# A change to a kernel

A Trainium2 kernel in raw Bass. Each change is traced through the code before it is run; then its result is given, and at the end why.

## The inputs

The reference program's inputs, by name, type and shape:

~~~text
x: float32 [1, 384, 384, 128]
L0_conv_norm_a: float32 [128]
L0_conv_norm_b: float32 [128]
L0_conv_Wl: float32 [128, 128]
L0_conv_bl: float32 [128]
L0_conv_Wr: float32 [128, 128]
L0_conv_br: float32 [128]
L0_conv_Wlg: float32 [128, 128]
L0_conv_blg: float32 [128]
L0_conv_Wrg: float32 [128, 128]
L0_conv_brg: float32 [128]
L0_conv_Wog: float32 [128, 128]
L0_conv_bog: float32 [128]
L0_conv_on_a: float32 [128]
L0_conv_on_b: float32 [128]
L0_conv_Wo: float32 [128, 128]
L0_conv_bo: float32 [128]
L0_ffn_gate_w: float32 [64, 128]
L0_ffn_gate_b: float32 [64]
L0_ffn_weight1: float32 [64, 129, 512]
L0_ffn_weight2: float32 [64, 513, 128]
~~~

## The kernel

This version passes the check below. Parts that the changes do not touch are left out, as marked.

~~~python
import math
from contextlib import ExitStack
import numpy as np
import concourse.bass as bass
from concourse import mybir
FP32 = mybir.dt.float32
BF16 = mybir.dt.bfloat16
F32R = mybir.dt.float32r
U32 = mybir.dt.uint32
I32 = mybir.dt.int32
ALU = mybir.AluOpType
ACT = mybir.ActivationFunctionType
AXX = mybir.AxisListType.X
P = 128
CHUNK = 512
TILES = CHUNK // P
CENTRED = 5
TOP = 8
PARTS = 3
P_BITS = 7
TILE_BITS = 3
STEP_BITS = P_BITS + TILE_BITS
EPS_CONV_IN = 1e-6
EPS = 1e-5
def shifted(i, b, k):
    return i + (b + k) // 2, (b + k) % 2
def in_range(i, b, k, steps):
    return not isinstance(i, int) or 0 <= 2 * i + b + k < steps
def mark(per_step, step, k):
    return per_step * (step + 2) + k
def chunk_mark(per_chunk, chunk, k):
    return per_chunk * (chunk + 4) + k
def settle(engine, tick):
    engine.sem_inc(tick, 1)
def pairs(engine, steps, body, drain=0, cuts=(), lead=2):
    first, last = lead, steps // 2 - 2
    for i in range(first):
        body(i)
    edges = [first + (last - first) * n // (len(cuts) + 1) for n in range(len(cuts) + 2)]
    for n in range(len(cuts) + 1):
        if edges[n] < edges[n + 1]:
            with engine.Fori(edges[n], edges[n + 1]) as i:
                body(i)
        if n < len(cuts):
            cuts[n]()
    for i in range(last, steps // 2 + drain):
        body(i)
def quads(engine, steps, body, drain=0):
    last = steps // 4 - 1
    body(0)
    with engine.Fori(1, last) as j:
        body(j)
    for j in range(last, steps // 4 + drain):
        body(j)
def shifted4(j, r, k):
    return j + (r + k) // 4, (r + k) % 4
def in_range4(j, r, k, steps):
    return not isinstance(j, int) or 0 <= 4 * j + r + k < steps
def halves_of(j, r):
    return 2 * j + r // 2, r % 2
def build(nc, x, norm_a, norm_b, Wl, bl, Wr, br, Wlg, blg, Wrg, brg, Wog, bog, on_a, on_b, Wo, bo,
          gate_w, gate_b, weight1, weight2, out):
    STEPS, DIM = x.shape[0], x.shape[3]
    EXPERTS, _, HIDDEN = weight1.shape
    TOKENS = STEPS * 2 * CHUNK
    GRID = math.isqrt(TOKENS)
    assert GRID * GRID == TOKENS
    NT = GRID // P
    HC = HIDDEN // P
    PICKS = TOP * EXPERTS
    GROUPS = PICKS // P
    BAND = 32
    BANDS = P // BAND
    SIDE = EXPERTS // BANDS
    WGROUP = 2 * BANDS
    WLOADS = EXPERTS // WGROUP
    KR = 2 * PARTS * PARTS
    out_rows = out.rearrange("s p t d -> (s p t) d")
    left_d = nc.dram_tensor("left_d", (DIM, TOKENS), FP32, kind="Internal").ap()
    right_d = nc.dram_tensor("right_d", (DIM, TOKENS), FP32, kind="Internal").ap()
    gate_d = nc.dram_tensor("gate_d", (DIM, TOKENS), FP32, kind="Internal").ap()
    mixed_d = nc.dram_tensor("mixed_d", (DIM, TOKENS), FP32, kind="Internal").ap()
    stat_d = nc.dram_tensor("stat_d", (2 * PARTS, TOKENS), BF16, kind="Internal").ap()
    picks_d = nc.dram_tensor("picks_d", (TOP, EXPERTS), FP32, kind="Internal").ap()
    with ExitStack() as ctx:
        def sb(name, shape, dt=FP32):
            return ctx.enter_context(nc.sbuf_tensor(name, shape, dt))
        def sem(name):
            return ctx.enter_context(nc.semaphore(name))
        W1_WORDS = EXPERTS * HIDDEN
        arena = sb("arena", [P, W1_WORDS])
        used = [0]
        def carve(pattern, **dims):
            size = int(np.prod(list(dims.values())))
            view = arena[:, used[0]:used[0] + size].rearrange(f"p ({pattern}) -> p {pattern}", **dims)
            used[0] += size
            return view
# ... lines 98 to 116 left out
        assert used[0] <= W1_WORDS
        w1_sb = arena[:, :].rearrange("p (j g n) -> p j g n", j=SIDE, g=BANDS)
        w2_in_w1 = arena[:, :].rearrange("p (j g c n) -> p j g c n", j=SIDE, g=BANDS, c=HC)
        late_arena = arena[:, W1_WORDS - 8 * CHUNK:].rearrange("p (k b h n) -> p k b h n", k=2, b=2, h=2)
        gated = late_arena[:, 0]
        summed = late_arena[:, 1].rearrange("p b h (c d) -> p b h c d", c=TILES)
        with ExitStack() as stage1_ctx:
            def early(name, shape, dt=FP32):
                return stage1_ctx.enter_context(nc.sbuf_tensor(name, shape, dt))
# ... lines 126 to 128 left out
        HI, LO = range(2)
        with ExitStack() as stage2_ctx:
            lr_parts = [stage2_ctx.enter_context(nc.sbuf_tensor(f"{name}_parts", [P, 2, 2, NT, GRID], F32R))
                        for name in ("left", "right")]
        LEFT, RIGHT = range(2)
        work = sb("work", [P, 2 * WGROUP * HIDDEN])
        tail_used = [WGROUP * HIDDEN]
        def tail(size):
            tail_used[0] += size
            assert tail_used[0] <= 2 * WGROUP * HIDDEN
            return work[:, tail_used[0] - size:tail_used[0]]
# ... lines 140 to 142 left out
        ys = wv[:, 3].rearrange("p b h (c d) -> p b h c d", c=TILES)
        w2_in_work = work[:, 0:WGROUP * HIDDEN].rearrange("p (j g c n) -> p j g c n", j=2, g=BANDS, c=HC)
        yt = sb("yt", [P, 2, 2, CHUNK])
        expo = sb("expo", [P, CHUNK])
        statrow = sb("statrow", [P, 4, 2, CHUNK], BF16)
        CANDS = STEPS * TOP
        WINDOWS = SIDE * BAND
        late = sb("late", [P, max(4 * CANDS, 2 * BANDS * WINDOWS) + max(CANDS, PICKS)])
        rstd_tok = late[:, 0:CANDS]
        cand = late[:, CANDS:2 * CANDS].rearrange("p (s k) -> p s k", k=TOP)
        cidx = late[:, 2 * CANDS:3 * CANDS].rearrange("p (s k) -> p s k", k=TOP)
        place = late[:, 3 * CANDS:4 * CANDS]
        base = late[:, 4 * CANDS:5 * CANDS].rearrange("p (s k) -> p s k", k=TOP)
        junk = late[:, max(4 * CANDS, 2 * BANDS * WINDOWS):]
        csum = sb("csum", [P, STEPS])
        wo_sb = sb("wo_sb", [P, DIM])
        cols = sb("cols", [P, 9])
        A_COL, B_COL, BLG, BL, BRG, BR, BOG, ONA = range(8)
# ... lines 161 to 171 left out
        MEAN, SQUARES = 1, 2
        def mean_of(b, t):
            return bn[:, b, t // 2, t % 2, MEAN:MEAN + 1]
        def over_tiles(v):
            return v.rearrange("p (q t) -> p q t", t=2)
        def two_tiles(v):
            return v.rearrange("p t d -> p d t")
        def six(v):
            return v.rearrange("p t k -> p (t k)")
# ... lines 181 to 222 left out
        def windows(words):
            return words.rearrange("p (g w) -> p g w", g=BANDS)
        def diagonal(w):
            return w[:, :, 0:(SIDE - 1) * (BAND + 1) + 1:BAND + 1]
        win1 = windows(yt[:, :, :, :].rearrange("p b h n -> p (b h n)"))
        win2_words = (arena[:, W1_WORDS - 2 * BANDS * WINDOWS:], late[:, 0:2 * BANDS * WINDOWS])
        win2 = [windows(win2_words[c // 2][:, c % 2 * BANDS * WINDOWS:(c % 2 + 1) * BANDS * WINDOWS]) for c in range(HC)]
        pick_row = sb("pick_row", [P, 2, TOP])
        b1_row = tail(HIDDEN)
# ... lines 232 to 236 left out
        banks = ctx.enter_context(nc.psum_tensor("banks", [P, 8, CHUNK], FP32))
        ps = [banks[:, n] for n in range(8)]
        HT_BANK = (3, 4, 6, 7)
# ... lines 240 to 279 left out
        s_rtc = sem("s_rtc")
        s_oin = [sem(f"s_oin{b}") for b in range(2)]
        s_x3 = [sem(f"s_x3{b}") for b in range(2)]
        s_sin = [sem(f"s_sin{r}") for r in range(4)]
        s_rc = sem("s_rc")
        s_c3 = sem("s_c3")
        s_w3 = sem("s_w3")
        s_g3 = sem("s_g3")
        s_z3 = sem("s_z3")
        s_r3 = sem("s_r3")
        s_zr = sem("s_zr")
        s_ra = sem("s_ra")
        s_v3 = sem("s_v3")
        s_n3 = sem("s_n3")
        s_y3 = sem("s_y3")
        s_t3 = sem("s_t3")
        s_p3 = sem("s_p3")
        s_l3 = sem("s_l3")
        s_m3 = sem("s_m3")
        s_k3 = sem("s_k3")
        s_e3 = sem("s_e3")
        s_q3 = sem("s_q3")
        s_ost = [sem(f"s_ost{b}") for b in range(2)]
        s_w1 = sem("s_w1")
        s_w2 = [sem(f"s_w2{n}") for n in range(WLOADS)]
        s_b1 = sem("s_b1")
        s_pack = sem("s_pack")
        s_hi = sem("s_hi")
        s_nm = sem("s_nm")
        s_we = sem("s_we")
        s_pick = sem("s_pick")
        s_rows = sem("s_rows")
        s_pst = sem("s_pst")
        s_all = sem("s_all")
        s_ri = sem("s_ri")
        s_gat = sem("s_gat")
        s_gvar = sem("s_gvar")
        s_gr = sem("s_gr")
        s_yg = sem("s_yg")
        s_pool = sem("s_pool")
        s_pl = sem("s_pl")
        s_h1 = sem("s_h1")
        s_pre = sem("s_pre")
        s_hid = sem("s_hid")
        s_ht = sem("s_ht")
        s_win = sem("s_win")
        s_clear = sem("s_clear")
# ... lines 327 to 332 left out
        def by_channel(t, h=None):
            return t.rearrange("c (s n) -> c s n", n=2 * CHUNK)
# ... lines 335 to 342 left out
        N_CONST = 5 + 1 + 8 + 1
        N_CONST2 = 3 * PARTS + 2 + BANDS
        N_POOL0 = 17
        block = ctx.enter_context(nc.Block())
        @block.sync
        def _(sp):
            def load_x(i, b):
                sp.wait_ge(s_xhat, mark(1, 2 * i + b - 2, 1))
                sp.wait_ge(s_xhp, mark(1, 2 * i + b - 2, 1))
                sp.dma_start(xin[:, b], x[2 * i + b]).then_inc(s_xin[b], 16)
# ... lines 353 to 369 left out
            sp.wait_ge(s_pool0, N_POOL0)
            for g in range(BANDS):
                sp.dma_start(b2_row[BAND * g:BAND * g + SIDE, :], weight2[SIDE * g:SIDE * (g + 1), HIDDEN, :]).then_inc(s_const2, 16)
            def stage1(i):
                for b in range(2):
                    s = 2 * i + b
                    if in_range(i, b, 4, STEPS):
                        load_x(*shifted(i, b, 4))
                    sp.wait_ge(s_prod, mark(4, s, 3))
                    sp.dma_start(left_w[:, s, :], left_sb[:, b]).then_inc(s_lst[b], 16)
                    sp.wait_ge(s_prod, mark(4, s, 4))
                    sp.dma_start(right_w[:, s, :], right_sb[:, b]).then_inc(s_rst[b], 16)
                    sp.wait_ge(s_sig, mark(6, s, 6))
                    sp.dma_start(gate_w_d[:, s, :], gate_sb[:, b]).then_inc(s_gst[b], 16)
            pairs(sp, STEPS, stage1)
            for b in range(2):
                sp.wait_ge(s_lst[b], 16 * (STEPS // 2))
                sp.wait_ge(s_rst[b], 16 * (STEPS // 2))
            def load_channel(i, b):
                sp.wait_ge(s_lo2, mark(2, 2 * i + b - 2, 2))
                sp.dma_start(rch[:, b], right_r[2 * i + b]).then_inc(s_right[b], 16)
                sp.dma_start(lch[:, b], left_r[2 * i + b]).then_inc(s_left[b], 16)
            def stage2(i):
                for b in range(2):
                    if in_range(i, b, 2, DIM):
                        load_channel(*shifted(i, b, 2))
                    if in_range(i, b, -1, DIM):
                        store_mixed(*shifted(i, b, -1))
            def store_mixed(i, b):
                sp.wait_ge(s_ev, mark(2, 2 * i + b, 1))
                sp.dma_start(mixed_w[2 * i + b], mix[:, b]).then_inc(s_mst[b], 16)
            load_channel(0, 0)
            load_channel(0, 1)
            pairs(sp, DIM, stage2, drain=1)
            for b in range(2):
                sp.wait_ge(s_mst[b], 16 * (DIM // 2))
                sp.wait_ge(s_gst[b], 16 * (STEPS // 2))
            def load_mixed(i, b):
                s = 2 * i + b
                sp.wait_ge(s_g3, mark(2, s - 2, 2))
                sp.dma_start(ot[:, b], mixed_r[s]).then_inc(s_oin[b], 16)
                sp.dma_start(gt[:, b], gate_r[s]).then_inc(s_oin[b], 16)
            def load_parts(j, r):
                s = 4 * j + r
                if not isinstance(j, int) or j > 0:
                    sp.wait_ge(s_z3, mark(2, s - 4, 2))
                settle(sp, s_tick_sp)
                sp.dma_start(statrow[0:KR, r], stat_r[s].broadcast_to([PARTS, 2 * PARTS, 2 * CHUNK])).then_inc(s_sin[r], 16)
            def load_x3(i, b):
                sp.dma_start(wv[:, 2, b].rearrange("p h (c d) -> p (h c) d", c=TILES), x[2 * i + b]).then_inc(s_x3[b], 16)
            def store_result(i, b):
                s = 2 * i + b
                sp.wait_ge(s_r3, mark(1, s, 1))
                sp.wait_ge(s_ra, mark(1, s, 1))
                settle(sp, s_tick_sp)
                sp.dma_start(out[s], late_arena[:, 1, b].rearrange("p h (c d) -> p (h c) d", c=TILES)).then_inc(s_ost[b], 16)
            def stage3(j):
                for r in range(4):
                    if in_range4(j, r, 3, STEPS):
                        load_parts(*shifted4(j, r, 3))
                    if in_range4(j, r, 2, STEPS):
                        load_mixed(*halves_of(*shifted4(j, r, 2)))
                    if in_range4(j, r, -1, STEPS):
                        store_result(*halves_of(*shifted4(j, r, -1)))
                    if in_range4(j, r, 1, STEPS):
                        load_x3(*halves_of(*shifted4(j, r, 1)))
# ... lines 436 to 443 left out
            for r in range(3):
                load_parts(0, r)
            quads(sp, STEPS, stage3, drain=1)
            w2_view = weight2[:, 0:HIDDEN, :].rearrange("(g j) (p c) n -> j p g (c n)", g=BANDS, c=HC)
            def load_w2(n):
                for j in range(2):
                    dst = w2_in_work[:, j] if n < 1 else w2_in_w1[:, 2 * n - 2 + j]
                    sp.dma_start(dst.rearrange("p g c n -> p g (c n)"), w2_view[2 * n + j]).then_inc(s_w2[n], 16)
            for b in range(2):
                sp.wait_ge(s_ost[b], 16 * (STEPS // 2))
            sp.wait_ge(s_t3, mark(2, STEPS - 1, 2))
            sp.wait_ge(s_clear, 1)
            for g in range(BANDS):
                sp.dma_start(b1_row[BAND * g:BAND * g + SIDE, :], weight1[SIDE * g:SIDE * (g + 1), DIM, :]).then_inc(s_b1, 16)
            load_w2(0)
            sp.wait_ge(s_pack, 1)
            sp.dma_start(pack_hi[:, :], pack[EXPERTS:2 * EXPERTS, :]).then_inc(s_hi, 16)
            sp.wait_ge(s_pick, 1)
            for hh in range(2):
                for kind in range(2):
                    sp.dma_start(rowpick[EXPERTS * hh:EXPERTS * (hh + 1), kind, :],
                                 pick[:, kind, hh:TOP:2],
                                 allow_slow_non_contiguous=True).then_inc(s_rows, 16)
            sp.dma_start(picks_d.rearrange("k e -> e k"), pick[:, 0, :],
                         allow_slow_non_contiguous=True).then_inc(s_pst, 16)
            sp.wait_ge(s_pst, 16)
            sp.dma_start(allpick[:, :], picks_d.rearrange("(o k) e -> o (k e)", o=1).broadcast_to([P, PICKS])).then_inc(s_all, 16)
            for g in range(BANDS):
                sp.dma_start(pick_row[BAND * g:BAND * g + SIDE, :, :], pick[SIDE * g:SIDE * (g + 1), :, :]).then_inc(s_prow, 16)
            for n in range(1, WLOADS):
                sp.wait_ge(s_h1, n + 1)
                load_w2(n)
        @block.gpsimd
        def _(pool):
            made = [0]
            def alone(instruction):
                made[0] += 1
                instruction.then_inc(s_pool0, 1)
                pool.wait_ge(s_pool0, made[0])
            alone(nc.gpsimd.memset(ident[:, :], 0.0))
            alone(nc.gpsimd.memset(sel[:, :], 0.0))
            alone(nc.gpsimd.memset(mhalf[:, :], -0.5))
            alone(nc.gpsimd.memset(half_off[0:EXPERTS, :], 0.0))
            alone(nc.gpsimd.memset(half_off[EXPERTS:P, :], float(CHUNK)))
            alone(nc.gpsimd.memset(exact[:, 1, :], 0.0))
            alone(nc.gpsimd.memset(rowsign[:, :], 1.0))
            alone(nc.gpsimd.memset(b2_row[:, :], 0.0))
            alone(nc.gpsimd.memset(pick_row[:, :, :], -1.0))
            alone(nc.gpsimd.memset(statrow[:, :, :, :], 0.0))
            alone(nc.gpsimd.memset(coef[:, :, :], 0.0))
            alone(nc.gpsimd.affine_select(out=ident[:, :], in_=ident[:, :], compare_op=ALU.not_equal, fill=1.0,
                                          base=0, pattern=[[-1, P]], channel_multiplier=1))
            for shift in (0, EXPERTS):
                alone(nc.gpsimd.affine_select(out=sel[:, :], in_=sel[:, :], compare_op=ALU.not_equal, fill=1.0,
# ... lines 498 to 504 left out
            def rstd(i, b):
                pool.wait_ge(s_var, mark(1, 2 * i + b, 1))
                nc.gpsimd.tensor_tensor(rs[:, b], vv[:, b], mhalf[:, 0:2 * TILES], ALU.pow).then_inc(s_rstd, 1)
            def centre_rest(i, b):
                pool.wait_ge(s_rstd, mark(1, 2 * i + b, 1))
                pool.wait_ge(s_xt, mark(2, 2 * i + b - 2, 2))
                settle(pool, s_tick_pool)
                for t in range(CENTRED, 2 * TILES):
                    last = nc.gpsimd.tensor_scalar(xhat[:, b, t], xin[:, b, t], mean_of(b, t),
                                                   rs[:, b, t:t + 1], ALU.subtract, ALU.mult)
                last.then_inc(s_xhp, 1)
            def low_half(i, b, c):
                pool.wait_ge(s_xn, chunk_mark(1, 2 * (2 * i + b) + c, 1))
                nc.gpsimd.tensor_tensor(x_parts[:, LO, b, c], xn[:, b, c], x_parts[:, HI, b, c], ALU.subtract).then_inc(s_lo, 1)
            def stage1(i):
                for b in range(2):
                    if in_range(i, b, 2, STEPS):
                        centre_rest(*shifted(i, b, 2))
                    if in_range(i, b, 1, STEPS):
                        low_half(*shifted(i, b, 1), 0)
                    if in_range(i, b, 3, STEPS):
                        rstd(*shifted(i, b, 3))
                    if in_range(i, b, 1, STEPS):
                        low_half(*shifted(i, b, 1), 1)
# ... lines 529 to 534 left out
            low_half(0, 0, 1)
            pairs(pool, STEPS, stage1)
            pool.wait_ge(s_setup, 3)
            for a in range(PARTS):
                pool.dma_start(coef[2 * PARTS * a:2 * PARTS * (a + 1), :, :], exact_p[:, a]).then_inc(s_coef, 16)
            def columns(i, b):
                s = 2 * i + b
                pool.wait_ge(s_r3, mark(1, s - 2, 1))
                pool.wait_ge(s_zr, mark(1, s - 2, 1))
                nc.gpsimd.tensor_copy(rcol[:, b], rstd_tok[:, bass.ds(s * 2 * TILES, 2 * TILES)]).then_inc(s_rc, 1)
            def gate(i, b):
                for h in range(2):
                    pool.wait_ge(s_w3, mark(2, 2 * i + b, h + 1))
                    nc.gpsimd.tensor_tensor(gated[:, b, h], gated[:, b, h], gt[:, b, h], ALU.mult).then_inc(s_g3, 1)
            def residual_rest(i, b):
                pool.wait_ge(s_x3[b], 16 * (i + 1))
                pool.wait_ge(s_zr, mark(1, 2 * i + b, 1))
                half = late_arena[:, 1, b, 1]
                nc.gpsimd.tensor_tensor(half, half, wv[:, 2, b, 1], ALU.add).then_inc(s_ra, 1)
            def negate_max(i, b):
                pool.wait_ge(s_e3, mark(1, 2 * i + b - 2, 1))
                pool.wait_ge(s_m3, mark(2, 2 * i + b, 1))
                settle(pool, s_tick_pool)
                nc.gpsimd.tensor_scalar(negmax[:, b], mx[:, b, 0:1], -1.0, 0.0, ALU.mult, ALU.add).then_inc(s_k3, 1)
            def keep(i):
                pool.wait_ge(s_m3, mark(2, 2 * i + 1, 2))
                nc.gpsimd.tensor_copy(cand[:, bass.ds(2 * i, 2), :], mx[:, :, :])
                nc.gpsimd.tensor_copy(cidx[:, bass.ds(2 * i, 2), :], ix[:, :, :]).then_inc(s_q3, 1)
            def scales(i, b):
                s = 2 * i + b
                pool.wait_ge(s_v3, mark(1, s, 1))
                pool.wait_ge(s_y3, mark(2, s - 2, 2))
                nc.gpsimd.tensor_tensor(rs[:, b], vv[:, b], mhalf[:, 0:2 * TILES], ALU.pow).then_inc(s_n3, 1)
            def stage3(i):
                for b in range(2):
                    if in_range(i, b, 1, STEPS):
                        columns(*shifted(i, b, 1))
                        gate(*shifted(i, b, 1))
                    if in_range(i, b, -4, STEPS):
                        negate_max(*shifted(i, b, -4))
                        if b:
                            keep(i - 2)
                    if in_range(i, b, -1, STEPS):
                        scales(*shifted(i, b, -1))
                    if in_range(i, b, 0, STEPS):
                        residual_rest(i, b)
            pool.wait_ge(s_rtc, NT * NT)
            columns(0, 0)
            gate(0, 0)
            pairs(pool, STEPS, stage3, drain=2)
            for b in range(2):
                pool.wait_ge(s_ost[b], 16 * (STEPS // 2))
            pool.wait_ge(s_t3, mark(2, STEPS - 1, 2))
            nc.gpsimd.memset(b1_row, 0.0).then_inc(s_clear, 1)
            alone(nc.gpsimd.memset(earlier, 1.0))
            alone(nc.gpsimd.affine_select(out=earlier, in_=earlier, compare_op=ALU.is_gt, fill=0.0,
                                          base=PICKS - P, pattern=[[-1, 2 * PICKS - P]], channel_multiplier=1))
            pool.wait_ge(s_l3, mark(2, STEPS - 1, 2))
            nc.gpsimd.memset(yt[:, :, :, :], 0.0).then_inc(s_clear, 1)
            pool.wait_ge(s_ri, 1)
            for g in range(GROUPS):
                pool.indirect_dma_start(xg[:, g, :], None, out_rows, bass.IndirectOffsetOnAxis(rowidx[:, g:g + 1], 0)).then_inc(s_gat, 16)
            nc.gpsimd.memset(win2_words[1], 0.0).then_inc(s_clear, 1)
            pool.wait_ge(s_gvar, 1)
            nc.gpsimd.tensor_tensor(rs[:, 0, 0:GROUPS], vv[:, 0, 0:GROUPS], mhalf[:, 0:GROUPS], ALU.pow).then_inc(s_gr, 1)
            pool.wait_ge(s_h1, 1)
            nc.gpsimd.memset(win2_words[0], 0.0).then_inc(s_clear, 1)
            pool.wait_ge(s_new, GROUPS)
            for g in range(GROUPS):
                pool.indirect_dma_start(out_rows, bass.IndirectOffsetOnAxis(scatidx[:, g:g + 1], 0), yg[:, g, :], None,
                                        bounds_check=TOKENS - 1, oob_is_err=False).then_inc(s_scat, 16)
            pool.wait_ge(s_scat, 16 * GROUPS)
        @block.scalar
        def _(act):
            act.sem_inc(s_xn, 2 * 2)
            act.sem_inc(s_sig, 2 * 6)
            act.sem_inc(s_ev, 2 * 2)
            act.sem_inc(s_hi2, 2 * 2)
            act.sem_inc(s_y3, 2 * 2)
            act.sem_inc(s_zr, 2)
            act.sem_inc(s_p3, 2 * 2)
            act.sem_inc(s_e3, 2)
            act.wait_ge(s_const, 16 * N_CONST)
            def scaled(i, b, c):
                n = 2 * (2 * i + b) + c
                act.wait_ge(s_xt, chunk_mark(1, n, 1))
                act.wait_ge(s_lo, chunk_mark(1, n - 4, 1))
                act.wait_ge(s_proj, chunk_mark(5, n - 4, 5))
                for dst in (xn[:, b, c], x_parts[:, HI, b, c]):
                    last = nc.scalar.activation(dst, ps[c][:, :], ACT.Identity, bias=cols[:, B_COL:B_COL + 1],
                                                scale=cols[:, A_COL:A_COL + 1])
                last.then_inc(s_xn, 1)
# ... lines 627 to 643 left out
            scaled(0, 0, 1)
            pairs(act, STEPS, stage1)
            def high_halves(i, b):
                act.wait_ge(s_right[b], 16 * (i + 1))
                act.wait_ge(s_mix, mark(1, 2 * i + b - 2, 1))
                nc.scalar.copy(lr_parts[RIGHT][:, HI, b], rch[:, b]).then_inc(s_hi2, 1)
                act.wait_ge(s_left[b], 16 * (i + 1))
                nc.scalar.copy(lr_parts[LEFT][:, HI, b], lch[:, b]).then_inc(s_hi2, 1)
            def stage2(i):
                for b in range(2):
                    if in_range(i, b, 1, DIM):
                        high_halves(*shifted(i, b, 1))
                    if in_range(i, b, -1, DIM):
                        evacuate(*shifted(i, b, -1))
            def evacuate(i, b):
                d = 2 * i + b
                act.wait_ge(s_mst[b], 16 * i)
                act.wait_ge(s_acc, mark(1, d - 2, 1))
                act.wait_ge(s_mix, mark(1, d, 1))
                mixed = banks[:, NT * b:NT * (b + 1), 0:GRID]
                nc.scalar.activation(mix[:, b], mixed, ACT.Copy, scale=1.0 / GRID).then_inc(s_ev, 1)
                nc.scalar.activation(mixsq[:, b], mixed, ACT.Square, scale=1.0 / GRID).then_inc(s_ev, 1)
            high_halves(0, 0)
            pairs(act, DIM, stage2, drain=1)
            for t in range(NT):
                act.wait_ge(s_mom, t + 1)
                nc.scalar.activation(rstd_map[:, t], sum2[:, t], ACT.Sqrt).then_inc(s_sq, 1)
            rstd_grid = rstd_tok.rearrange("p (i c) -> p i c", c=NT)
            for t in range(NT):
                for c in range(NT):
                    n = t * NT + c
                    act.wait_ge(s_rtp, n + 1)
                    nc.scalar.copy(rstd_grid[:, t * P:(t + 1) * P, c], ps[n % 2][:, 0:P]).then_inc(s_rtc, 1)
            act.wait_ge(s_mix, mark(1, DIM - 1, 1))
            act.wait_ge(s_acc, mark(1, DIM - 1, 1))
            act.wait_ge(s_stst, 16 * 2 * PARTS)
            act.wait_ge(s_rtp, NT * NT)
            for b in range(2):
                act.wait_ge(s_mst[b], 16 * (DIM // 2))
                act.wait_ge(s_gst[b], 16 * (STEPS // 2))
                act.wait_ge(s_lst[b], 16 * (STEPS // 2))
                act.wait_ge(s_rst[b], 16 * (STEPS // 2))
            w1_view = weight1[:, 0:DIM, :].rearrange("(g j) p n -> j p g n", g=BANDS)
            def load_w1(n):
                j, first = n // 2, BANDS // 2 * (n % 2)
                some = slice(first, first + BANDS // 2)
                act.dma_start(w1_sb[:, j, some], w1_view[j, :, some]).then_inc(s_w1, 16)
            def exponentials(i, b):
                s = 2 * i + b
                act.wait_ge(s_m3, mark(2, s, 2))
                act.wait_ge(s_k3, mark(1, s, 1))
                act.wait_ge(s_e3, mark(1, s - 1, 1))
                nc.scalar.activation(expo[:, :], ps[6 + b][:, :], ACT.Exp, bias=negmax[:, b],
                                     accum_out=csum[:, bass.ds(s, 1)]).then_inc(s_e3, 1)
            def scale_rest(i, b):
                s = 2 * i + b
                act.wait_ge(s_rc, mark(1, s, 1))
                act.wait_ge(s_ost[b], 16 * i)
                act.wait_ge(s_y3, mark(2, s - 2, 2))
                act.wait_ge(s_z3, mark(2, s, 2))
                for c in range(TILES):
                    last = nc.scalar.activation(summed[:, b, 1, c], ps[3][:, c * P:(c + 1) * P], ACT.Copy,
                                                scale=rcol[:, b, TILES + c:TILES + c + 1])
                last.then_inc(s_zr, 1)
            def copy_transposed(i, b):
                s = 2 * i + b
                act.wait_ge(s_l3, mark(2, s - 2, 2))
                for h in range(2):
                    act.wait_ge(s_t3, mark(2, s, h + 1))
                    nc.scalar.copy(yt[:, b, h], ps[4 + h][:, :]).then_inc(s_p3, 1)
            def normalise(i, b):
                s = 2 * i + b
                act.wait_ge(s_n3, mark(1, s, 1))
                act.wait_ge(s_t3, mark(2, s - 2, 2))
                for h in range(2):
                    for c in range(TILES):
                        k = TILES * h + c
                        last = nc.scalar.activation(ys[:, b, h, c], summed[:, b, h, c], ACT.Copy, scale=rs[:, b, k:k + 1])
                    last.then_inc(s_y3, 1)
            def stage3(i):
                for b in range(2):
                    if in_range(i, b, 0, STEPS):
                        scale_rest(i, b)
                    if in_range(i, b, -4, STEPS):
                        exponentials(*shifted(i, b, -4))
                    if in_range(i, b, -1, STEPS):
                        normalise(*shifted(i, b, -1))
                    if in_range(i, b, -2, STEPS):
                        copy_transposed(*shifted(i, b, -2))
            cuts = [lambda n=n: load_w1(n) for n in range(4 * (WLOADS - 1))]
            pairs(act, STEPS, stage3, drain=2, cuts=cuts)
            act.wait_ge(s_z3, mark(2, STEPS - 1, 2))
            for b in range(2):
                act.wait_ge(s_ost[b], 16 * (STEPS // 2))
            for n in range(4 * (WLOADS - 1), 4 * WLOADS):
                load_w1(n)
            act.wait_ge(s_nm, 1)
            nc.scalar.activation(wexp[:, :], cand[:, :, 0], ACT.Exp, bias=negm[:, :]).then_inc(s_we, 1)
            act.wait_ge(s_nm, 2)
            nc.scalar.activation(zscale[:, :], both[:, 0, 0:2 * TOP:TOP], ACT.Exp, bias=negbest[:, :]).then_inc(s_we, 1)
            nc.scalar.activation(pick[:, 1, :], best[:, :], ACT.Exp, bias=negbest[:, :]).then_inc(s_we, 1)
            act.wait_ge(s_pre, 1)
            nc.scalar.activation(hid, hid, ACT.Gelu).then_inc(s_hid, 1)
        @block.vector
        def _(dve):
            chain = [0]
            def link(instruction):
                chain[0] += 1
                instruction.then_inc(s_dve, 1)
                dve.wait_ge(s_dve, chain[0])
            for s_, n in ((s_bn, 1), (s_var, 1), (s_xhat, 1), (s_prod, 4), (s_acc, 1),
                          (s_w3, 2), (s_r3, 1), (s_v3, 1), (s_m3, 2)):
                dve.sem_inc(s_, 2 * n)
            for s_, n in ((s_lo2, 2), (s_rstd, 1), (s_xhp, 1), (s_lo, 2), (s_rc, 1), (s_g3, 2), (s_ra, 1), (s_n3, 1), (s_k3, 1), (s_q3, 1)):
                dve.sem_inc(s_, 2 * n)
            def statistics(i, b):
                s = 2 * i + b
                dve.wait_ge(s_xin[b], 16 * (i + 1))
                dve.wait_ge(s_xhp, mark(1, s - 2, 1))
                settle(dve, s_tick_dve)
                for q in range(TILES):
                    last = nc.vector.bn_stats(six(bn[:, b, q]), two_tiles(xin[:, b, 2 * q:2 * q + 2]))
                last.then_inc(s_bn, 1)
                dve.wait_ge(s_bn, mark(1, s, 1))
                nc.vector.tensor_scalar(over_tiles(vv[:, b]), bn[:, b, :, :, SQUARES], (1.0 + EPS) / DIM, EPS_CONV_IN * EPS,
                                        ALU.mult, ALU.add).then_inc(s_var, 1)
            def centre(i, b):
                dve.wait_ge(s_rstd, mark(1, 2 * i + b, 1))
                dve.wait_ge(s_xt, mark(2, 2 * i + b - 2, 2))
                for t in range(CENTRED):
                    last = nc.vector.tensor_scalar(xhat[:, b, t], xin[:, b, t], mean_of(b, t),
                                                   rs[:, b, t:t + 1], ALU.subtract, ALU.mult)
                last.then_inc(s_xhat, 1)
            def product(i, b, c, side):
                n = 2 * (2 * i + b) + c
                stored, bank, col, sig, dst = ((s_lst, 3, BL, sig_l, left_sb), (s_rst, 5, BR, sig_r, right_sb))[side]
                dve.wait_ge(stored[b], 16 * i)
                dve.wait_ge(s_sig, chunk_mark(3, n, side + 1))
                dve.wait_ge(s_proj, chunk_mark(5, n, 2 * side + 2))
                nc.vector.scalar_tensor_tensor(out=dst[:, b, CHUNK * c:CHUNK * (c + 1)], in0=ps[bank][:, :],
                                               scalar=cols[:, col:col + 1], in1=sig[:, c], op0=ALU.add,
                                               op1=ALU.mult).then_inc(s_prod, 1)
            def stage1(i):
                for b in range(2):
                    if in_range(i, b, 2, STEPS):
                        centre(*shifted(i, b, 2))
                    product(i, b, 0, 0)
                    product(i, b, 0, 1)
                    if in_range(i, b, 3, STEPS):
                        statistics(*shifted(i, b, 3))
                    product(i, b, 1, 0)
                    product(i, b, 1, 1)
# ... lines 796 to 809 left out
            nc.vector.memset(sum2[:, :, :], 0.0)
            pairs(dve, STEPS, stage1)
            dve.wait_ge(s_const2, 16 * N_CONST2)
            dve.wait_ge(s_pool0, N_POOL0)
# ... lines 814 to 820 left out
            def low_halves(i, b):
                for n, (side, whole) in enumerate(((RIGHT, rch), (LEFT, lch))):
                    dve.wait_ge(s_hi2, mark(2, 2 * i + b, n + 1))
                    parts = lr_parts[side]
                    nc.vector.tensor_tensor(parts[:, LO, b], whole[:, b], parts[:, HI, b], ALU.subtract).then_inc(s_lo2, 1)
            def moments(i, b):
                d = 2 * i + b
                dve.wait_ge(s_ev, mark(2, d, 1))
                dve.wait_ge(s_acc, mark(1, d - 1, 1))
                nc.vector.tensor_tensor(sum1[:, :, :], sum1[:, :, :], mix[:, b], ALU.add)
                dve.wait_ge(s_ev, mark(2, d, 2))
                nc.vector.tensor_tensor(sum2[:, :, :], sum2[:, :, :], mixsq[:, b], ALU.add).then_inc(s_acc, 1)
            def stage2(i):
                for b in range(2):
                    if in_range(i, b, 1, DIM):
                        low_halves(*shifted(i, b, 1))
                    if in_range(i, b, -1, DIM):
                        moments(*shifted(i, b, -1))
            low_halves(0, 0)
            pairs(dve, DIM, stage2, drain=1)
            dve.wait_ge(s_acc, mark(1, DIM - 1, 1))
            link(nc.vector.tensor_scalar(sum1[:, :, :], sum1[:, :, :], 1.0 / DIM, None, ALU.mult))
# ... lines 843 to 845 left out
            for t in range(NT):
                nc.vector.tensor_scalar(sum2[:, t], sum2[:, t], 0.0, EPS, ALU.max, ALU.add).then_inc(s_mom, 1)
            def split3(value, first):
                link(nc.vector.tensor_copy(split[:, first], value))
                link(nc.vector.tensor_tensor(value, value, split[:, first], ALU.subtract))
                link(nc.vector.tensor_copy(split[:, first + 1], value))
                link(nc.vector.tensor_tensor(value, value, split[:, first + 1], ALU.subtract))
                link(nc.vector.tensor_copy(split[:, first + 2], value))
            split3(sum1, 0)
            nc.vector.engine_nop().then_inc(s_split, 1)
# ... lines 856 to 865 left out
            def weighted(i, b):
                for h in range(2):
                    dve.wait_ge(s_oin[b], 32 * (i + 1))
                    dve.wait_ge(s_c3, mark(2, 2 * i + b, h + 1))
                    dve.wait_ge(s_z3, mark(2, 2 * i + b - 2, h + 1))
                    nc.vector.scalar_tensor_tensor(out=gated[:, b, h], in0=ot[:, b, h], scalar=cols[:, ONA:ONA + 1],
                                                   in1=ps[h][:, :], op0=ALU.mult, op1=ALU.add).then_inc(s_w3, 1)
            def residual(i, b):
                s = 2 * i + b
                dve.wait_ge(s_rc, mark(1, s, 1))
                dve.wait_ge(s_x3[b], 16 * (i + 1))
                dve.wait_ge(s_ost[b], 16 * i)
                dve.wait_ge(s_y3, mark(2, s - 2, 2))
                dve.wait_ge(s_z3, mark(2, s, 1))
                for c in range(TILES):
                    last = nc.vector.scalar_tensor_tensor(out=summed[:, b, 0, c], in0=ps[2][:, c * P:(c + 1) * P],
                                                          scalar=rcol[:, b, c:c + 1], in1=xs[:, b, 0, c],
                                                          op0=ALU.mult, op1=ALU.add)
                last.then_inc(s_r3, 1)
            def statistics3(i, b, h):
                summed_by = (s_r3, s_ra)[h]
                dve.wait_ge(summed_by, mark(1, 2 * i + b, 1))
                for q in range(TILES // 2):
                    last = nc.vector.bn_stats(six(bn[:, b, TILES // 2 * h + q]), two_tiles(summed[:, b, h, 2 * q:2 * q + 2]))
                if h:
                    last.then_inc(s_bn, 1)
            def moments3(i, b):
                s = 2 * i + b
                dve.wait_ge(s_bn, mark(1, STEPS + s, 1))
                dve.wait_ge(s_n3, mark(1, s - 2, 1))
                settle(dve, s_tick_dve)
                nc.vector.tensor_scalar(over_tiles(vv[:, b]), bn[:, b, :, :, SQUARES], 1.0 / DIM, EPS,
                                        ALU.mult, ALU.add).then_inc(s_v3, 1)
            def best_values(i, b):
                s = 2 * i + b
                dve.wait_ge(s_l3, mark(2, s, 2))
                dve.wait_ge(s_q3, 2 + i)
                dve.wait_ge(s_k3, mark(1, s - 2, 1))
                settle(dve, s_tick_dve)
                nc.vector.max(mx[:, b], ps[6 + b][:, :]).then_inc(s_m3, 1)
            def best_places(i, b):
                s = 2 * i + b
                dve.wait_ge(s_m3, mark(2, s, 1))
                settle(dve, s_tick_dve)
                nc.vector.max_index(ix[:, b], mx[:, b], ps[6 + b][:, :]).then_inc(s_m3, 1)
            def stage3(i):
                for b in range(2):
                    if in_range(i, b, 1, STEPS):
                        weighted(*shifted(i, b, 1))
                    if in_range(i, b, -1, STEPS):
                        statistics3(*shifted(i, b, -1), 0)
                        statistics3(*shifted(i, b, -1), 1)
                        moments3(*shifted(i, b, -1))
                    if in_range(i, b, 0, STEPS):
                        residual(i, b)
                    if in_range(i, b, -3, STEPS):
                        best_values(*shifted(i, b, -3))
                        best_places(*shifted(i, b, -3))
            weighted(0, 0)
            pairs(dve, STEPS, stage3, drain=2)
            dve.wait_ge(s_q3, 2 + STEPS // 2)
            dve.wait_ge(s_e3, mark(1, STEPS - 1, 1))
# ... lines 928 to 949 left out
            def each(v):
                return v.rearrange("p (o k) -> p o k", o=1)
            def of(v):
                return v.rearrange("p (k o) -> p k o", o=1)
# ... lines 954 to 996 left out
            dve.wait_ge(s_clear, 2)
            nc.vector.tensor_copy(diagonal(win1), ps[0][:, 0:EXPERTS].rearrange("p (g j) -> p g j", g=BANDS)).then_inc(s_pl, 1)
            dve.wait_ge(s_all, 16)
            dve.wait_ge(s_pool0, N_POOL0 + 2)
# ... lines 1001 to 1007 left out
            nc.vector.tensor_copy(scatidx[:, :], scatf[:, :])
            dve.wait_ge(s_prow, 16 * BANDS)
            for k in range(TOP):
                dst = wt if k == 0 else wtk
                link(nc.vector.tensor_scalar(dst[:, :], allpick[:, :], pick_row[:, 0, k:k + 1], pick_row[:, 1, k:k + 1],
                                             ALU.is_equal, ALU.mult))
                if k:
                    link(nc.vector.tensor_tensor(wt[:, :], wt[:, :], wtk[:, :], ALU.add))
            dve.wait_ge(s_b1, 16 * BANDS)
            dve.wait_ge(s_h1, WLOADS)
            nc.vector.tensor_tensor(hid, b1_row, ps[2][:, :], ALU.add).then_inc(s_pre, 1)
            dve.wait_ge(s_clear, 4)
            for c in range(HC):
                dve.wait_ge(s_ht, c + 1)
                nc.vector.tensor_copy(diagonal(win2[c]), ps[HT_BANK[c]][:, 0:P].rearrange(
                    "p (g w) -> p g w", g=BANDS)[:, :, 0:SIDE]).then_inc(s_win, 1)
            dve.wait_ge(s_h2, 1)
            nc.vector.tensor_tensor(eo[:, :], b2_row[:, :], ps[1][:, 0:DIM], ALU.add).then_inc(s_eo, 1)
# ... lines 1026 to 1029 left out
        def _(pe):
            for s_, n in ((s_xt, 2), (s_proj, 10), (s_mix, 1), (s_c3, 2), (s_z3, 2), (s_t3, 2), (s_l3, 2)):
                pe.sem_inc(s_, 2 * n)
            TERMS = ((LO, HI), (HI, LO), (HI, HI))
            def transposes(i, b, c):
                s, n = 2 * i + b, 2 * (2 * i + b) + c
                pe.wait_ge(s_xhat, mark(1, s, 1))
                if c:
                    pe.wait_ge(s_xhp, mark(1, s, 1))
                pe.wait_ge(s_xn, chunk_mark(1, n - 2, 1))
                for t in range(TILES):
                    last = nc.tensor.transpose(ps[c][:, t * P:(t + 1) * P], xhat[:, b, TILES * c + t], ident[:, :])
                last.then_inc(s_xt, 1)
            def projections(i, b, c):
                n = 2 * (2 * i + b) + c
                pe.wait_ge(s_lo, chunk_mark(1, n, 1))
                free = ((s_sig, 3, 1), (s_prod, 2, 1), (s_sig, 3, 2), (s_prod, 2, 2), (s_sig, 3, 3))
                for k, (reader, per, at) in enumerate(free):
                    pe.wait_ge(reader, chunk_mark(per, n - 1, at))
                    for wq, xq in TERMS:
                        last = nc.tensor.matmul(ps[2 + k][:, :], w_parts[:, wq, k], x_parts[:, xq, b, c],
                                                start=((wq, xq) == TERMS[0]), stop=((wq, xq) == TERMS[-1]))
                    last.then_inc(s_proj, 1)
            def stage1(i):
                for b in range(2):
                    for c in range(2):
                        if in_range(i, b, 1, STEPS):
                            transposes(*shifted(i, b, 1), c)
                        projections(i, b, c)
# ... lines 1059 to 1064 left out
            pe.wait_ge(s_setup, 2)
            pairs(pe, STEPS, stage1)
            pe.wait_ge(s_xn, mark(2, STEPS - 1, 2))
            pe.wait_ge(s_sig, mark(6, STEPS - 1, 6))
            pe.wait_ge(s_prod, mark(4, STEPS - 1, 4))
            def stage2(i):
                for b in range(2):
# ... lines 1072 to 1074 left out
                    for rq, lq in terms:
                        ready = {(HI, HI): (s_hi2, 2), (LO, HI): (s_lo2, 1), (HI, LO): (s_lo2, 2)}[rq, lq]
                        pe.wait_ge(ready[0], mark(2, d, ready[1]))
                        for t in range(NT):
                            for k in range(NT):
                                last = nc.tensor.matmul(
                                    ps[NT * b + t][:, 0:GRID], lr_parts[RIGHT][:, rq, b, k, t * P:(t + 1) * P],
                                    lr_parts[LEFT][:, lq, b, k], start=((rq, lq) == terms[0] and k == 0),
                                    stop=((rq, lq) == terms[-1] and k == NT - 1))
                    last.then_inc(s_mix, 1)
            pairs(pe, DIM, stage2)
            pe.wait_ge(s_ev, mark(2, DIM - 1, 2))
            pe.wait_ge(s_rmap, 1)
# ... lines 1088 to 1093 left out
            def outer(j, r):
                s = 4 * j + r
                pe.wait_ge(s_sin[r], 16 * (j + 1))
                for h in range(2):
                    pe.wait_ge(s_w3, mark(2, s - 1, h + 1))
                    nc.tensor.matmul(ps[h][:, :], coef[:, 0, :], statrow[:, r, h, :], start=True, stop=True).then_inc(s_c3, 1)
            def project(j, r):
                s, b = 4 * j + r, r % 2
                for h in range(2):
                    pe.wait_ge(s_g3, mark(2, s, h + 1))
                    pe.wait_ge((s_r3, s_zr)[h], mark(1, s - 1, 1))
                    for c in range(TILES):
                        tok = slice(c * P, (c + 1) * P)
                        nc.tensor.matmul(ps[2 + h][:, tok], gated[:, b, h, tok], wo_sb[:, :], start=True, stop=False)
                        last = nc.tensor.matmul(ps[2 + h][:, tok], statrow[:, r, h, tok], coef[:, 1, :], start=False, stop=True)
                    last.then_inc(s_z3, 1)
            def transposes3(i, b):
                s = 2 * i + b
                for h in range(2):
                    pe.wait_ge(s_y3, mark(2, s, h + 1))
                    pe.wait_ge(s_p3, mark(2, s - 1, h + 1))
                    for c in range(TILES):
                        last = nc.tensor.transpose(ps[4 + h][:, c * P:(c + 1) * P], ys[:, b, h, c], ident[:, :])
                    last.then_inc(s_t3, 1)
            def logits(i, b):
                s = 2 * i + b
                pe.wait_ge(s_e3, mark(1, s - 2, 1))
                for h in range(2):
                    pe.wait_ge(s_p3, mark(2, s, h + 1))
                    nc.tensor.matmul(ps[6 + b][EXPERTS * h:EXPERTS * (h + 1), :], gate_t[:, :], yt[:, b, h],
                                     start=True, stop=True).then_inc(s_l3, 1)
            def stage3(j):
                for r in range(4):
                    if in_range4(j, r, 1, STEPS):
                        outer(*shifted4(j, r, 1))
                    if in_range4(j, r, 0, STEPS):
                        project(j, r)
                    if in_range4(j, r, -3, STEPS):
                        logits(*halves_of(*shifted4(j, r, -3)))
                    if in_range4(j, r, -2, STEPS):
                        transposes3(*halves_of(*shifted4(j, r, -2)))
            pe.wait_ge(s_rtc, NT * NT)
            pe.wait_ge(s_coef, 16 * PARTS)
            pe.wait_ge(s_setup, 3)
            outer(0, 0)
            quads(pe, STEPS, stage3, drain=1)
            pe.wait_ge(s_r3, mark(1, STEPS - 1, 1))
            pe.wait_ge(s_zr, mark(1, STEPS - 1, 1))
            pe.wait_ge(s_p3, mark(2, STEPS - 1, 2))
            pe.wait_ge(s_e3, mark(1, STEPS - 1, 1))
            pe.wait_ge(s_yg, 1)
            for g in range(GROUPS):
                last = nc.tensor.matmul(ps[0][:, 0:EXPERTS], yg[:, g], sel[:, :], start=(g == 0), stop=(g == GROUPS - 1))
            last.then_inc(s_pool, 1)
            pe.wait_ge(s_pl, 1)
            pe.wait_ge(s_w1, 16 * 2 * SIDE)
            order = (WLOADS - 1,) + tuple(range(WLOADS - 1))
            for n in order:
                for j in (2 * n, 2 * n + 1):
                    for g in range(BANDS):
                        last = nc.tensor.matmul(ps[2][BAND * g:BAND * (g + 1), :], win1[:, g, BAND * j:BAND * (j + 1)],
                                                w1_sb[:, j, g], start=(j == 2 * order[0]), stop=(j == 2 * order[-1] + 1))
                last.then_inc(s_h1, 1)
            pe.wait_ge(s_hid, 1)
            for c in range(HC):
                nc.tensor.transpose(ps[HT_BANK[c]][:, 0:P], hid[:, c::HC], ident[:, :]).then_inc(s_ht, 1)
            pe.wait_ge(s_win, HC)
            for n in range(WLOADS):
                pe.wait_ge(s_w2[n], 32)
                for j in (2 * n, 2 * n + 1):
                    w2 = w2_in_work[:, j] if n == 0 else w2_in_w1[:, j - 2]
                    for c in range(HC):
                        for g in range(BANDS):
                            last = nc.tensor.matmul(ps[1][BAND * g:BAND * (g + 1), 0:DIM], win2[c][:, g, BAND * j:BAND * (j + 1)],
                                                    w2[:, g, c], start=(j == 0 and c == 0), stop=(j == SIDE - 1 and c == HC - 1))
            last.then_inc(s_h2, 1)
            pe.wait_ge(s_eo, 1)
            for g in range(GROUPS):
                last = nc.tensor.matmul(ps[5][:, g * DIM:(g + 1) * DIM], wt[:, g * P:(g + 1) * P], eo[:, :], start=True, stop=True)
            last.then_inc(s_del, 1)
_INS = ["x", "L0_conv_norm_a", "L0_conv_norm_b", "L0_conv_Wl", "L0_conv_bl", "L0_conv_Wr", "L0_conv_br",
        "L0_conv_Wlg", "L0_conv_blg", "L0_conv_Wrg", "L0_conv_brg", "L0_conv_Wog", "L0_conv_bog",
        "L0_conv_on_a", "L0_conv_on_b", "L0_conv_Wo", "L0_conv_bo", "L0_ffn_gate_w", "L0_ffn_gate_b",
        "L0_ffn_weight1", "L0_ffn_weight2"]
def by_step(a):
    return a.reshape(-1, 2 * TILES, P, a.shape[-1]).transpose(0, 2, 1, 3)
def by_token(a, shape):
    return np.ascontiguousarray(a.transpose(0, 2, 1, 3)).reshape(shape)
def kernel(**inputs):
# ... lines 1183 to 1186 left out
    for name in _INS:
# ... lines 1188 to 1190 left out
        args.append(nc.dram_tensor(f"in_{name}_dram", a.shape, mybir.dt.from_np(a.dtype), kind="ExternalInput").ap())
    result = nc.dram_tensor("out_0_dram", arrays["in_x_dram"].shape, FP32, kind="ExternalOutput").ap()
# ... lines 1193 to 1196 left out
~~~

## The check

Each version is built for the chip and then run in the instruction-level simulator with its race detector on. The run must end, and the outputs must be finite and agree with the reference within bounds. A version can fail by a data race, a semaphore race, a deadlock, NaN or inf, wrong values, a read of memory that it has not written, or a refusal by the build. The simulator fills memory that was never written with NaN and refuses most reads of bytes that still belong to an earlier tile.

## Change 1, to the kernel above

~~~diff
--- before.py
+++ after.py
@@ -300,7 +300,7 @@
         s_e3 = sem("s_e3")
         s_q3 = sem("s_q3")
         s_ost = [sem(f"s_ost{b}") for b in range(2)]
-        s_w1 = sem("s_w1")
+        s_w1 = [sem(f"s_w1{n}") for n in range(WLOADS)]
         s_w2 = [sem(f"s_w2{n}") for n in range(WLOADS)]
         s_b1 = sem("s_b1")
         s_pack = sem("s_pack")
@@ -471,7 +471,7 @@
             for g in range(BANDS):
                 sp.dma_start(pick_row[BAND * g:BAND * g + SIDE, :, :], pick[SIDE * g:SIDE * (g + 1), :, :]).then_inc(s_prow, 16)
             for n in range(1, WLOADS):
-                sp.wait_ge(s_h1, n + 1)
+                sp.wait_ge(s_h1, n)
                 load_w2(n)
         @block.gpsimd
         def _(pool):
@@ -597,7 +597,7 @@
             nc.gpsimd.memset(win2_words[1], 0.0).then_inc(s_clear, 1)
             pool.wait_ge(s_gvar, 1)
             nc.gpsimd.tensor_tensor(rs[:, 0, 0:GROUPS], vv[:, 0, 0:GROUPS], mhalf[:, 0:GROUPS], ALU.pow).then_inc(s_gr, 1)
-            pool.wait_ge(s_h1, 1)
+            pool.wait_ge(s_h1, WLOADS)
             nc.gpsimd.memset(win2_words[0], 0.0).then_inc(s_clear, 1)
             pool.wait_ge(s_new, GROUPS)
             for g in range(GROUPS):
@@ -685,9 +685,8 @@
                 act.wait_ge(s_rst[b], 16 * (STEPS // 2))
             w1_view = weight1[:, 0:DIM, :].rearrange("(g j) p n -> j p g n", g=BANDS)
             def load_w1(n):
-                j, first = n // 2, BANDS // 2 * (n % 2)
-                some = slice(first, first + BANDS // 2)
-                act.dma_start(w1_sb[:, j, some], w1_view[j, :, some]).then_inc(s_w1, 16)
+                for j in range(2 * n, 2 * n + 2):
+                    act.dma_start(w1_sb[:, j], w1_view[j]).then_inc(s_w1[n], 16)
             def exponentials(i, b):
                 s = 2 * i + b
                 act.wait_ge(s_m3, mark(2, s, 2))
@@ -722,6 +721,9 @@
                     last.then_inc(s_y3, 1)
             def stage3(i):
                 for b in range(2):
+                    if isinstance(i, int) and 2 * i + b == STEPS:
+                        for n in range(WLOADS - 1):
+                            load_w1(n)
                     if in_range(i, b, 0, STEPS):
                         scale_rest(i, b)
                     if in_range(i, b, -4, STEPS):
@@ -730,13 +732,11 @@
                         normalise(*shifted(i, b, -1))
                     if in_range(i, b, -2, STEPS):
                         copy_transposed(*shifted(i, b, -2))
-            cuts = [lambda n=n: load_w1(n) for n in range(4 * (WLOADS - 1))]
-            pairs(act, STEPS, stage3, drain=2, cuts=cuts)
+            pairs(act, STEPS, stage3, drain=2)
             act.wait_ge(s_z3, mark(2, STEPS - 1, 2))
             for b in range(2):
                 act.wait_ge(s_ost[b], 16 * (STEPS // 2))
-            for n in range(4 * (WLOADS - 1), 4 * WLOADS):
-                load_w1(n)
+            load_w1(WLOADS - 1)
             act.wait_ge(s_nm, 1)
             nc.scalar.activation(wexp[:, :], cand[:, :, 0], ACT.Exp, bias=negm[:, :]).then_inc(s_we, 1)
             act.wait_ge(s_nm, 2)
@@ -1146,13 +1146,12 @@
                 last = nc.tensor.matmul(ps[0][:, 0:EXPERTS], yg[:, g], sel[:, :], start=(g == 0), stop=(g == GROUPS - 1))
             last.then_inc(s_pool, 1)
             pe.wait_ge(s_pl, 1)
-            pe.wait_ge(s_w1, 16 * 2 * SIDE)
-            order = (WLOADS - 1,) + tuple(range(WLOADS - 1))
-            for n in order:
+            for n in range(WLOADS):
+                pe.wait_ge(s_w1[n], 32)
                 for j in (2 * n, 2 * n + 1):
                     for g in range(BANDS):
                         last = nc.tensor.matmul(ps[2][BAND * g:BAND * (g + 1), :], win1[:, g, BAND * j:BAND * (j + 1)],
-                                                w1_sb[:, j, g], start=(j == 2 * order[0]), stop=(j == 2 * order[-1] + 1))
+                                                w1_sb[:, j, g], start=(j == 0), stop=(j == SIDE - 1))
                 last.then_inc(s_h1, 1)
             pe.wait_ge(s_hid, 1)
             for c in range(HC):
~~~

### Trace

1. Hunks in order.
 - `s_w1` becomes a list of `WLOADS` semaphores.
 - SP's wait before `load_w2(n)` goes from `s_h1 >= n + 1` to `s_h1 >= n`. It guards `w2_in_w1`.
 - Pool's wait before clearing `win2_words[0]` goes from `s_h1 >= 1` to `WLOADS`.
 - `load_w1(n)` now moves two whole `j` slices and increments `s_w1[n]`.
 - ACT's `stage3` issues loads 0 to `WLOADS - 2` where `2 * i + b == STEPS`.
 - The `cuts` go, and the final load becomes `load_w1(WLOADS - 1)`.
 - PE takes the groups in natural order with a wait per group. The `start`/`stop` conditions on `ps[2]` change.

2. Sizes. `half_off[EXPERTS:P]` and the pack over `2 * EXPERTS` fit EXPERTS = 64, giving SIDE = 16, WGROUP = 8 and WLOADS = 8. `HT_BANK` has four entries and `HC = HIDDEN // P`, so take HC = 4 and HIDDEN = 512. The arena is then 32768 words. One `j` of `w1_sb` is 4 * 512 = 2048 words, so group n covers words 4096n to 4096n + 4095. `late_arena` is the last 8 * 512 = 4096 words, exactly group 7 (28672 to 32767). `win2_words[0]` is the last 2 * 4 * 512 = 4096 words, also group 7. The old 32 half-slices and the new 8 * 2 slices cover the same 16 values of `j`.

3. Does the new load fire exactly once? `pairs(act, STEPS, stage3, drain=2)` runs integers 0 and 1, a `Fori` from 2 to STEPS/2 - 2, then integers to STEPS/2 + 1. The `isinstance` test excludes the loop register. `2 * i + b == STEPS` needs i = STEPS/2, b = 0, which is in the drain. With empty `cuts`, `edges` is [first, last], one loop. So loads 0 to 6 go out once and `load_w1(7)` once after the drain. Each semaphore gets two increments of 16, hence 32.

4. Could loads 0 to 6 overwrite live data? They write words 0 to 28671, below `late_arena`. The old code wrote those same words from the first cut inside the loop, so a live stage 3 buffer there would already be lost in the passing version. The waits that release earlier use of the arena (`s_mix`, `s_acc`, `s_stst`, `s_rtp`, `s_mst`, `s_gst`, `s_lst`, `s_rst`) all stand before the loop, unchanged, and ACT passes them first. Later issue weakens none of them.

5. Group 7 replaces `gated` and `summed`. Before it ACT still waits on `s_z3` of the last step (PE has read `gated`) and on both `s_ost` (the stores have read `summed`). ACT's own `normalise` reads `summed`; the last `copy_transposed` waits `s_t3`, which PE raises only after `s_y3`. DVE's `bn_stats` reads precede `s_v3`, then `s_n3`, which `normalise` awaited. Every reader is retired before the write.

6. Is the DMA operand legal? `w1_sb[:, j]` is [128, 4, 512], partition first, and `w1_view[j]` is p, g, n: the same shape with a contiguous last dim. There are 128 * 4 = 512 runs of 2 KiB. At k = 16 engines that is a few dozen per engine, far below the 65,535 of the Trainium skill's DMA page. No cast is involved.

7. The same DMA page warns that DMAs in flight sharing a semaphore can meet an intermediate count. Can `pe.wait_ge(s_w1[n], 32)` pass early? Only two DMAs ever touch `s_w1[n]`, each adding 16, so 32 is the whole total and needs both complete. A per-group wait on the old single semaphore would have been unsafe; splitting the list removes that. Seven more semaphores are allocated; the full count cannot be formed because lines 240 to 279 and 327 to 332 are left out.

8. PE order. For n = 0, `s_w1[0] >= 32`, then j = 0, 1; for n = 3, j = 6, 7; for n = 7, j = 14, 15. Each quadrant g writes `ps[2][32g:32g+32]`. Its first matmul is j = 0 with `start`, its last j = 15 with `stop`. The PSUM page says `first_mm` clears the bank on the written quadrants only, so the four starts at j = 0 leave one another alone. A `start` left at the old j = 14 would discard twelve or more terms, but the condition was changed with the order. `win1` is ready through `s_pl`. The sum is the same sixteen terms rotated, so the values stay within rounding.

9. SP reuse. `load_w2(n)` for n ≥ 1 writes `w2_in_w1[:, 2n-2]` and `2n-1`, which is w1 group n - 1. `s_h1` reaches n when group n - 1 is done: at n = 1 the destination is j = 0, 1 after group 0; at n = 4 it is j = 6, 7 after group 3; at n = 7 it is j = 12, 13 after group 6. The increment sits on the last matmul of each group, and the tensor page states that matmuls complete in program order. Is the earlier w1 DMA into those words also ordered? PE waited for its full count before those matmuls, so yes. With the old order the extra 1 stood for group 7 going first; that is accounted for.

10. Pool clears `win2_words[0]`, group 7, which PE now reads last. With `s_h1 >= 1` the memset would race those reads; `WLOADS` requires all eight groups. This also orders it after the group 7 DMA, since PE awaited `s_w1[7]`. No w2 load writes j = 14, 15.

11. Does the later Pool wait close a cycle? Before it Pool has already issued the gathers, three clears and `s_gr`. The fourth clear is awaited by DVE only after DVE's own `s_h1 >= WLOADS` and the addition that raises `s_pre`. PE reaches 8 needing only `s_pl` (DVE after `s_clear >= 2`) and the w1 loads. The final load needs `s_ost` and `s_z3`, neither fed by the clear. After group 7, PE needs `s_hid`, then `s_win`; `s_win` follows the fourth clear, without a return path. SP's w2 loads do not gate `s_h1`. `s_clear` still totals 4.

12. Names: `load_w1` is defined before `stage3`, its inner `j` is local, and every printed use of `s_w1` is converted. Left-out lines of `stage1`, `stage2` and `kernel` do not bear on this handover.

13. The order change moves four coupled points: the `start`/`stop` flags, the w2 wait, the window clear and the load semaphores. All agree. The riskiest access is the `win2_words[0]` clear over group 7, closed by `pool.wait_ge(s_h1, WLOADS)`. A pass is forecast; the residual risk is in unseen lines.

Verdict before the run: it passes the check (chance of passing: 93 in 100).

### Result

The version passed the check. It also gave the right result on a Trainium2 chip.

## Why change 1 passed

A near version failed with a data race:

~~~text
RaceCondition: Single-core race (core 0)
WRITE(arena) without proper synchronization with prior op WRITE(arena) that updates s_w17 to 16, but this WRITE only waited on s_w17 >= 0. The prior op is SDMA packets on HWDGE queue of Activation (qActDynamicHW) engines 0,1,2,3,4,5,6,7,8,9,10,11,12,13,14,15 (#14 on engine 0).
Prior Instruction I-2196 : ACT DMACopy wait:S[s_ost1]>=1152 out=[dt.float32@arena_set+28672:[[32768, 128], [512, 4], [1, 512]]] in=[dt.float32@in_L0_ffn_weight1_dram_set+924672:[[512, 128], [1056768, 4], [1, 512]]] queue=qActDynamicHW mode=Copy oob_is_err=True cce_op=AluOpType.bypass single_packet=False ant_dge_precooked=True  update:S[s_w17]+=16
[cut]
~~~

From that version to this one:

~~~diff
--- before.py
+++ after.py
@@ -598,5 +598,5 @@
             pool.wait_ge(s_gvar, 1)
             nc.gpsimd.tensor_tensor(rs[:, 0, 0:GROUPS], vv[:, 0, 0:GROUPS], mhalf[:, 0:GROUPS], ALU.pow).then_inc(s_gr, 1)
-            pool.wait_ge(s_h1, 1)
+            pool.wait_ge(s_h1, WLOADS)
             nc.gpsimd.memset(win2_words[0], 0.0).then_inc(s_clear, 1)
             pool.wait_ge(s_new, GROUPS)
~~~

The change rotates PE's order: group `WLOADS - 1`, first in the old `order`, is now multiplied last. Its words are the last 4096 of `arena`, from 28672, and `win2_words[0]` is carved from the same end, so the Pool `memset(win2_words[0], 0.0)` writes over the weights of that group. In the old order `pool.wait_ge(s_h1, 1)` meant that this group was finished; in the new order it means only that group 0 is.

The line that keeps the change right is `pool.wait_ge(s_h1, WLOADS)`. PE raises `s_h1` to `WLOADS` only after `pe.wait_ge(s_w1[n], 32)` for the last group and its matmuls, so the clear follows both the load and the reads.

The near version differs in that one line. Its message names an ACT `DMACopy` writing `arena_set+28672`, updating `S[s_w17]`, and a later write to `arena` that had waited only on `s_w17 >= 0`. The cut message does not print the second instruction; it is likely the Pool memset. With `s_h1 >= 1` nothing carries `s_w1[7]` to Pool. The deciding rule, that unordered overlapping writes are a race, comes from the message; the overlap comes from the code.

The trace in hindsight. The forecast was right. Step 10 decided it: it put the clear on group 7 and noted that `WLOADS` orders it after the group 7 DMA as well as after PE's reads. That DMA is what the near version's message names; step 10 expected the shorter wait to race "those reads", which no run shows as the first report, though those reads would be unordered too.

The printed `arena_set+28672`, the row of 32768 and the [512, 4], [1, 512] pattern confirm step 2's inferred sizes, and `s_w17` confirms `WLOADS` = 8. Steps 3, 8 and 9 recount correctly. The pass settles, for the simulator, the doubts about unseen lines in steps 7 and 13; the chip run gave the right result.

To carry over. When a change alters the order in which groups of a shared buffer are consumed, recheck every wait that counted on a particular group being first, including waits on other engines that clear or reload its bytes, and confirm that the new count also covers the DMA that filled them.
